# Move of the casts, group-step planes and window presets from GpSimd to ScalarE, and of the dst group starts to VectorE

A Trainium2 kernel in raw Bass, reviewed for correctness before it was run.

## The reference

~~~python
import numpy as np
import jax
import jax.numpy as jnp
def _softmax(x, axis=-1):
    return jax.nn.softmax(x, axis=axis)
def _gelu(x):
    return jax.nn.gelu(x, approximate=True)
def _silu(x):
    return jax.nn.silu(x)
def _sigmoid(x):
    return jax.nn.sigmoid(x)
def _layernorm(x, axis=-1, eps=1e-05):
    m = jnp.mean(x, axis=axis, keepdims=True)
    v = jnp.var(x, axis=axis, keepdims=True)
    return (x - m) / jnp.sqrt(v + eps)
def _scatter_add(tgt, idx, src, axis=0):
    return tgt.at[idx].add(src)
def _segment_sum(src, seg, n):
    return jax.ops.segment_sum(src, seg, n)
kernel_name = 'mk_gnn_preln_d2_gnn_r64_59b6d0'
def setup_inputs(seed: int=0):
    np.random.seed(seed)
    _w = jnp.asarray
    def _rec_inputs():
        import jax
        import jax.numpy as jnp
        _gk = jax.random.key(seed)
        x = -0.000202 + 1 * jax.random.normal(jax.random.fold_in(_gk, 1), (100000, 64), jnp.float32)
        src = jax.random.randint(jax.random.fold_in(_gk, 2), (50000,), 0, 100000, jnp.int32)
        dst = jax.random.randint(jax.random.fold_in(_gk, 3), (50000,), 0, 100000, jnp.int32)
        _o = jnp.argsort(dst, stable=True)
        src = src[_o]
        dst = dst[_o]
        edge_attr_32 = -5.16925e-05 + 1.00005 * jax.random.normal(jax.random.fold_in(_gk, 13), (50000, 32), jnp.float32)
        return (x, src, dst, edge_attr_32)
    x, src, dst, edge_attr_32 = _rec_inputs()
    def _L0_gnn_setup():
        import jax, jax.numpy as jnp
        import numpy as np
        N_NODES = 100000
        N_EDGES = 50000
        EDGE_OUT = 32
        HID = 128
        NODE_OUT = 64
        N_GRAPHS = 16
        key = jax.random.key(seed)
        ks = jax.random.split(key, 9)
        x = jax.random.normal(ks[0], (N_NODES, 64), dtype=jnp.float32)
        edge_index = jax.random.randint(ks[1], (2, N_EDGES), 0, N_NODES, dtype=jnp.int64)
        edge_attr = jax.random.normal(ks[2], (N_EDGES, EDGE_OUT), dtype=jnp.float32)
        u = jax.random.normal(ks[3], (N_GRAPHS, 1), dtype=jnp.float32)
        batch = jnp.sort(jax.random.randint(ks[4], (N_NODES,), 0, N_GRAPHS, dtype=jnp.int64))
        d_in = 3 * EDGE_OUT + 1
        W1 = jax.random.normal(ks[5], (d_in, HID), dtype=jnp.float32) / np.sqrt(d_in)
        b1 = jnp.zeros((HID,), dtype=jnp.float32)
        W2 = jax.random.normal(ks[6], (HID, NODE_OUT), dtype=jnp.float32) / np.sqrt(HID)
        b2 = jnp.zeros((NODE_OUT,), dtype=jnp.float32)
        return {'x': x, 'edge_index': edge_index, 'edge_attr': edge_attr, 'u': u, 'batch': batch, 'W1': W1, 'b1': b1, 'W2': W2, 'b2': b2}
    _L0_gnn_all = _L0_gnn_setup()
    _L0_gnn_in = {k: v for k, v in _L0_gnn_all.items() if k in ('u', 'W1', 'b1', 'W2', 'b2')}
    del _L0_gnn_all
    def _L1_gnn_setup():
        import jax, jax.numpy as jnp
        import numpy as np
        N_NODES = 100000
        key = jax.random.key(seed)
        k1, k2, k3, k4, k5 = jax.random.split(key, 5)
        feat = jax.random.normal(k1, (N_NODES, 64), dtype=jnp.float32)
        W = jax.random.normal(k2, (64, 64), dtype=jnp.float32) * 0.125
        b = jax.random.normal(k3, (64,), dtype=jnp.float32) * 0.01
        E = 25000
        src = jax.random.randint(k4, (E,), 0, N_NODES, dtype=jnp.int32)
        dst = jax.random.randint(k5, (E,), 0, N_NODES, dtype=jnp.int32)
        return {'feat': feat, 'W': W, 'b': b, 'src': src, 'dst': dst}
    _L1_gnn_all = _L1_gnn_setup()
    _L1_gnn_in = {k: v for k, v in _L1_gnn_all.items() if k in ('W', 'b')}
    del _L1_gnn_all
    return {'x': x, 'src': src, 'dst': dst, 'edge_attr_32': edge_attr_32, 'L0_gnn_u': _L0_gnn_in['u'], 'L0_gnn_W1': _L0_gnn_in['W1'], 'L0_gnn_b1': _L0_gnn_in['b1'], 'L0_gnn_W2': _L0_gnn_in['W2'], 'L0_gnn_b2': _L0_gnn_in['b2'], 'L1_gnn_W': _L1_gnn_in['W'], 'L1_gnn_b': _L1_gnn_in['b']}
def reference(x, src, dst, edge_attr_32, L0_gnn_u, L0_gnn_W1, L0_gnn_b1, L0_gnn_W2, L0_gnn_b2, L1_gnn_W, L1_gnn_b):
    import jax
    import jax.numpy as jnp
    def _L0_gnn_ref(x, edge_index, edge_attr, u, batch, W1, b1, W2, b2):
        import jax, jax.numpy as jnp
        import numpy as np
        N_NODES = 100000
        N_EDGES = 50000
        EDGE_OUT = 32
        HID = 128
        NODE_OUT = 64
        N_GRAPHS = 16
        N = x.shape[0]
        row = edge_index[0]
        seg_sum = jax.ops.segment_sum(edge_attr, row, num_segments=N)
        seg_max = jax.ops.segment_max(edge_attr, row, num_segments=N)
        cnt = jax.ops.segment_sum(jnp.ones((edge_attr.shape[0], 1), edge_attr.dtype), row, num_segments=N)
        seg_mean = seg_sum / jnp.maximum(cnt, 1.0)
        seg_max = jnp.where(cnt > 0, seg_max, 0.0)
        h = jnp.concatenate([seg_sum, seg_max, seg_mean, u[batch]], axis=1)
        h = jax.nn.relu(h @ W1 + b1)
        return h @ W2 + b2
    def _L1_gnn_ref(feat, W, b, src, dst):
        import jax, jax.numpy as jnp
        import numpy as np
        N_NODES = 100000
        agg = jax.ops.segment_sum(feat[src], dst, num_segments=feat.shape[0])
        h = agg @ W.T + b
        return jax.nn.relu(h)
    edge_index = jnp.stack([src, dst])
    batch0 = jnp.zeros((100000,), jnp.int32)
    h = jnp.maximum(_layernorm(x, axis=-1), 0.0)
    x = x + _L0_gnn_ref(h, edge_index, edge_attr_32, L0_gnn_u, batch0, L0_gnn_W1, L0_gnn_b1, L0_gnn_W2, L0_gnn_b2)
    h = jnp.maximum(_layernorm(x, axis=-1), 0.0)
    x = x + _L1_gnn_ref(h, L1_gnn_W, L1_gnn_b, src, dst)
    return x
_drawn_inputs = setup_inputs
def setup_inputs(seed=0):
    import zlib
    import numpy as np
    out = dict(_drawn_inputs(seed))
    spreads = {'L0_gnn_b1': (0.0, 0.1), 'L0_gnn_b2': (0.0, 0.1)}
    factors = {'L1_gnn_b': 8.0}
    for name, (base, spread) in spreads.items():
        noise = np.random.default_rng([zlib.crc32(name.encode()), seed]).standard_normal(out[name].shape)
        drawn = base * np.exp(spread * noise) if base else spread * noise
        out[name] = jnp.asarray(drawn.astype(out[name].dtype))
    for name, factor in factors.items():
        out[name] = (out[name] * factor).astype(out[name].dtype)
    return out
~~~

## The kernel before

This version passed the check below.

Parts that the change does not touch are left out, as marked.

~~~python
from contextlib import ExitStack
import concourse.bass as bass
from concourse import mybir
F32 = mybir.dt.float32
I32 = mybir.dt.int32
U32 = mybir.dt.uint32
BF16 = mybir.dt.bfloat16
F16 = mybir.dt.float16
ALU = mybir.AluOpType
ACT = mybir.ActivationFunctionType
AX = mybir.AxisListType
P = 128
N = 100000
E = 50000
FE = 32
D = 64
HID = 128
EPS = 1e-5
COLS = 512
POS = P * COLS
BT = 4
BLK = BT * P
BLOCKS = -(-E // BLK)
PAIRS = BLOCKS // 2
STEP = 1024
UNIT = 128
PER = 8
WP = 112
CONST = (126, 127)
AHEAD = 2
REC = 66
KEY = 64
GROUPS = 800
SPAN = 12
LAST = BLOCKS * PER
PAD = GROUPS * UNIT
DUMMY = STEP
ROWS = BLOCKS * STEP + DUMMY
HALF_E = E // 2
LOW = 15
SPLIT = 507 * P
LOW_TOP = SPLIT + 255
HIGH_ADD = 2 ** 16 + 256 - SPLIT
BIG = 3.4028e38
XRING = 8
HRING = 2
RRING = 4
WRING = 4
ORING = 3
SRC_REC, SRC_WIN, SRC_HOT, SRC_EXP, SRC_ADD, SRC_PUT = 1, 4, 6, 7, 8, 10
DST_TAKE, DST_CONV, DST_REC, DST_WIN, DST_HOT, DST_EXP, DST_ADD, DST_PUT = 2, 3, 4, 8, 10, 11, 12, 14
# ... lines 52 to 57 left out
def build(nc, x, src, dst, edge_attr, u, W1, b1, W2, b2, W, b, out):
    T = nc.dram_tensor("node_table", [ROWS, D], F32).ap()
    rows_src = nc.dram_tensor("rows_src", [3, POS], F32).ap()
    rows_dst = nc.dram_tensor("rows_dst", [1, POS], F32).ap()
    recs = [nc.dram_tensor(f"records{s}", [(BLOCKS + 1) * BLK, REC], F32).ap() for s in range(2)]
    with ExitStack() as ctx:
        def sb(name, shape, dt=F32):
            return ctx.enter_context(nc.sbuf_tensor(name, shape, dt))
        def ps(name, shape):
            return ctx.enter_context(nc.psum_tensor(name, shape, F32))
        def sem(name):
            return ctx.enter_context(nc.semaphore(name))
# ... lines 70 to 77 left out
        pos_f = sb("pos_f", [P, COLS])
        next_pos = sb("next_pos", [P, COLS])
        low_i = sb("low_i", [P, COLS], I32)
        dummy_f = sb("dummy_f", [P, COLS])
        prow_i = sb("prow_i", [P, P], I32)
        flip = sb("flip", [P, 7, P])
        psign_i = sb("psign_i", [P, 1], I32)
        psign = sb("psign", [P, 1])
        eps_t = sb("eps_t", [P, 1])
        shifted = sb("shifted", [P, P + 2])
        node_of = sb("node_of", [P, 2 * UNIT], BF16)
        base_i = sb("base_i", [P, GROUPS], I32)
        node_i16 = base_i[:, 0:2 * UNIT]
        base_f = sb("base_f", [P, GROUPS])
        group_of = sb("group_of", [P, GROUPS], F16)
        span_f = sb("span_f", [P, SPAN])
        limit_i = sb("limit_i", [1, GROUPS], I32)
        limit = sb("limit", [1, GROUPS])
        pad_rec = sb("pad_rec", [P, DUMMY // P * D])
        w1_s = sb("w1_s", [96, HID])
        w1u = sb("w1u", [P, 1])
        b1_s = sb("b1_s", [P, 1])
        u_s = sb("u_s", [P, 1])
        w2_s = sb("w2_s", [P, D])
        b2_bc = sb("b2_bc", [P, D])
# ... lines 103 to 195 left out
        s_v = sem("vector_step")
        s_src = sem("src_loaded")
        s_pad = sem("pads_set")
        s_dpad = sem("dst_pads_set")
        s_dstl = sem("dst_loaded")
        s_dplane = sem("dst_planes")
        s_dturn = sem("dst_turned")
        s_dcols = sem("dst_columns")
        s_bound = sem("bounds_made")
        s_signs = sem("signs_summed")
        s_above = sem("above_made")
        s_near = sem("dst_starts_read")
        s_rows1 = sem("dst_starts_checked")
        s_base = sem("starts_summed")
        s_wrong = sem("wrong_counted")
        s_wsum = sem("wrong_summed")
        s_fast = sem("choice_made")
        table_ok = sem("table_ok")
        s_tail = sem("tail_filled")
        s_tt = two("to_turn")
        s_pt = two("pe_turned")
        s_pw = sem("pe_weights")
        s_flip = sem("flips_counted")
        s_keys = sem("keys_made")
        s_gi = sem("gather_indices_ready")
# ... lines 221 to 285 left out
        def _(sp):
# ... lines 287 to 303 left out
            sp.dma_start(wb_s[D:D + 1, :], as_row(b)).then_inc(s_w, 16)
            sp.wait_ge(s_dpad, 1)
            full = E // COLS
            for t, a in ((dn_i, dst), (ds_i, src)):
                sp.dma_start(t[0:full, :], as_rows(a[0:full * COLS])).then_inc(s_dstl, 16)
                sp.dma_start(t[full:full + 1, 0:E - full * COLS], as_row(a[full * COLS:E])).then_inc(s_dstl, 16)
            sp.dma_start(pair[0:full - 1, :], as_rows(dst[COLS - 1:COLS - 1 + (full - 1) * COLS])[:, 0:2]).then_inc(s_dstl, 16)
            sp.dma_start(pair[full - 1:full, :], as_row(dst[full * COLS - 1:full * COLS + 1])).then_inc(s_dstl, 16)
            sp.wait_ge(s_const, 1)
            for s in range(2):
                sp.dma_start(recs[s][BLOCKS * BLK:, :].rearrange("(p t) r -> p (t r)", t=BT), pad_rec[:, 0:BT * REC]).then_inc(s_tail, 16)
            for t in (T, out):
                sp.dma_start(t[BLOCKS * STEP:ROWS, :].rearrange("(p c) d -> p (c d)", p=P), pad_rec[:, :]).then_inc(s_tail, 16)
# ... lines 317 to 323 left out
            def windows(side, m):
# ... lines 325 to 333 left out
                for q in range(PER // 2):
                    if side == 0:
                        sp.dma_start(win[g % WRING][0:WP, 2 * q:2 * q + 2, :],
                                     recs[side][bass.ds(at[2 * q], 2 * WP), :].rearrange("(a p) r -> p a r", a=2)).then_inc(win_in[g % WRING], 16)
                    else:
                        sp.dma_start(win[g % WRING][0:WP, q, :], recs[side][bass.ds(at[q], WP), :]).then_inc(win_in[g % WRING], 16)
            def load_dense(side, k, table):
                if k >= 2 or side == 1:
                    sp.wait_ge(added, BLOCKS * side + max(2 * k - 2, 0))
                if side == 0 and k == PAIRS - 1:
                    sp.dma_start(din[k % 2][:, 0, :], x[STEP * 2 * k:STEP * (2 * k + 1), :].rearrange("(p t) d -> p (t d)", p=P)).then_inc(d_in[side][k % 2], 16)
# ... lines 345 to 350 left out
            for k in range(2):
                for r in range(3):
                    sp.dma_start(c_rows[k][FE * r:FE * (r + 1), :],
                                 rows_src[r, 2 * BLK * k:2 * BLK * (k + 1)].partition_broadcast(FE)).then_inc(rows_in[k], 16)
            for n in range(BLOCKS + SRC_PUT + 2):
                if n == SRC_WIN:
                    sp.wait_ge(s_preset, WRING)
                    sp.wait_ge(s_tail, 64)
                    sp.wait_ge(s_start, 1)
# ... lines 360 to 379 left out
            with sp.Else():
# ... lines 381 to 395 left out
                def load_records(side):
                    with nc.sync.Fori(0, BLOCKS) as n:
                        sp.dma_start(rec[0][:, :, 0:D], recs[side][bass.ds(BLK * n, BLK), 0:D].rearrange("(p t) d -> p t d", t=BT)).then_inc(g_row_in[side], 16)
                        sp.wait_ge(g_sent[side], 16 * BT * (n + 1))
                        sp.sem_inc(sp_steps, 1)
# ... lines 401 to 415 left out
                with nc.sync.Fori(0, BLOCKS) as n:
                    sp.dma_start(c_rows[0][0:D, 0:BLK], rows_dst[0, bass.ds(BLK * n, BLK)].partition_broadcast(D)).then_inc(g_c, 16)
                    sp.wait_ge(g_rec, n + 1)
                    sp.dma_start(recs[1][bass.ds(BLK * n, BLK), 0:D].rearrange("(p t) d -> p t d", t=BT), whole[:, :, :]).then_inc(g_stored, 16)
                    sp.wait_ge(g_stored, 16 * (n + 1))
                    sp.sem_inc(sp_steps, 1)
                load_records(1)
        @block.gpsimd
        def _(pool):
# ... lines 425 to 427 left out
                step[0] += 1
                ins.then_inc(s_pool, 1)
                pool.wait_ge(s_pool, step[0])
            link(g.iota(pos_i[:, :], [[1, COLS]], base=0, channel_multiplier=COLS))
            link(g.iota(psign_i[:, :], [[1, 1]], base=0, channel_multiplier=1))
            link(g.iota(prow_i[:, :], [[1, P]], base=0, channel_multiplier=0))
            for m in range(7):
                g.iota(flip[:, m, :].bitcast(I32), [[2 ** (6 - m), P]], base=64, channel_multiplier=0).then_inc(s_flip, 1)
            pool.wait_ge(s_flip, 7)
            link(g.memset(dn_i[:, :], PAD))
            g.memset(ds_i[:, :], 0).then_inc(s_dpad, 1)
            pool.wait_ge(s_dpad, 1)
            pool.wait_ge(s_keys, 1)
            link(g.iota(node_i16[:, :], [[1, 2 * UNIT]], base=0, channel_multiplier=0))
            link(g.tensor_copy(node_of[:, :], node_i16[:, :]))
            link(g.iota(base_i[:, :], [[UNIT, GROUPS]], base=0, channel_multiplier=0))
            link(g.tensor_copy(base_f[:, :], base_i[:, :]))
            link(g.iota(limit_i[:, :], [[BLK, GROUPS // PER], [0, PER]], base=(AHEAD + 1) * BLK - 2 * WP, channel_multiplier=0))
            link(g.tensor_copy(limit[:, :], limit_i[:, :]))
            link(g.iota(base_i[:, :], [[1, GROUPS]], base=0, channel_multiplier=0))
            link(g.tensor_copy(group_of[:, :], base_i[:, :]))
            link(g.tensor_scalar(span_f[:, :], prow_i[:, 0:SPAN], 0.5, None, ALU.add))
            link(g.memset(eps_t[:, :], EPS))
            link(g.memset(one[:, :], 1.0))
            link(g.memset(one_b[:, :], 1.0))
            link(g.memset(wrong[:, :], 0.0))
            link(g.memset(pad_rec[:, :], -1.0))
            link(g.memset(gagg[D:D + 1, :], 1.0))
            link(g.memset(wd[:, :, :], 0.0))
            for t in rec:
                link(g.memset(t[:, :, :], 0.0))
            link(g.memset(ident[:, :], 0.0))
            link(g.memset(less[:, 0:1], 0.0))
            g.affine_select(out=ident[:, :], in_=ident[:, :], compare_op=ALU.not_equal, fill=1.0, base=0,
                                 pattern=[[-1, P]], channel_multiplier=1).then_inc(s_const, 1)
            pool.wait_ge(s_const, 1)
            link(g.memset(shifted[:, :], 0.0))
            link(g.affine_select(out=shifted[:, :], in_=shifted[:, :], compare_op=ALU.not_equal, fill=1.0, base=1,
                                 pattern=[[-1, P + 2]], channel_multiplier=1))
            pool.wait_ge(s_dstl, 96)
            link(g.tensor_copy(dn_f[:, :], dn_i[:, :]))
            g.tensor_copy(ds_f[:, :], ds_i[:, :]).then_inc(s_dplane, 1)
            pool.wait_ge(s_dplane, 1)
            pool.wait_ge(s_bound, 1)
            for k in range(SPAN):
                link(g.tensor_scalar(above[:, k, :], group_of[:, :], bound_u[:, k:k + 1], None, ALU.is_gt))
            pool.wait_ge(s_signs, SPAN)
            link(g.tensor_scalar(less[:, 1:SPAN + 1], signs[:, :], 0.5, COLS / 2, ALU.mult, ALU.add))
            g.tensor_tensor(in_group[:, :], less[:, 1:SPAN + 1], less[:, 0:SPAN], ALU.subtract).then_inc(s_above, 1)
            pool.wait_ge(s_near, 1)
            link(g.tensor_tensor(over2[:, :], limit[:, :], start_f[:, :], ALU.subtract))
            link(g.tensor_scalar(over[:, :], over2[:, :], 0.0, None, ALU.max))
            link(g.tensor_tensor(over[:, :], limit[:, :], over[:, :], ALU.subtract))
            link(g.tensor_copy(start_row[1][:, :], over[:, :]))
            link(g.tensor_scalar(over2[:, :], over2[:, :], 0.0, None, ALU.is_lt))
            link(g.tensor_tensor(over[:, 0:LAST], start_f[:, 1:LAST + 1], start_f[:, 0:LAST], ALU.subtract))
            link(g.tensor_scalar(over[:, 0:LAST], over[:, 0:LAST], float(WP), None, ALU.is_gt))
            g.tensor_tensor(over[:, 0:LAST], over[:, 0:LAST], over2[:, 0:LAST], ALU.add).then_inc(s_rows1, 1)
            pool.wait_ge(s_wts, 1)
            for t in hot0:
                link(g.memset(t[96:P, :, :, :], 0.0))
                link(g.tensor_copy(t[96:P, :, 0:2, :], ident[96:P, CONST[0]:CONST[0] + 1].unsqueeze(2).unsqueeze(3).to_broadcast([P - 96, PER // 2, 2, UNIT])))
            for r, t in enumerate(win):
                link(g.memset(t[96:P, :, :], 0.0))
                g.tensor_copy(t[96:P, :, 0:D], added_rows[96:P, :].unsqueeze(1).to_broadcast([P - 96, PER, D])).then_inc(s_preset, 1)
                pool.wait_ge(s_preset, r + 1)
            def gather_attr(n):
                if n >= XRING:
                    pool.wait_ge(turned, n - XRING + 1)
                for t in range(BT):
                    g.indirect_dma_start(
                        out=xa[n % XRING][:, t, 0:FE], out_offset=None, in_=edge_attr,
                        in_offset=bass.IndirectOffsetOnAxis(ap=gi[0][:, BT * n + t:BT * n + t + 1], axis=0)).then_inc(gathered[n % XRING], 16)
            def gather_x(n):
                k = BLOCKS + n
                if n < XRING:
                    pool.wait_ge(turned, k - XRING + 1)
                else:
# ... lines 506 to 516 left out
            for r, t in enumerate(hot1):
                g.tensor_copy(t[96:P, :, :], ident[96:P, CONST[1]:CONST[1] + 1].unsqueeze(2).to_broadcast([P - 96, PER, UNIT])).then_inc(s_preset1, 1)
                pool.wait_ge(s_preset1, r + 1)
            pool.wait_ge(s_fast, 1)
# ... lines 521 to 550 left out
        @block.scalar
        def _(act):
            s = nc.scalar
            def count_below(plane):
                for k in range(SPAN):
                    last = s.activation(sign_out[:, :], plane[:, :], ACT.Sign, bias=bound[:, k:k + 1], scale=-1.0,
                                        accum_out=signs[:, k:k + 1])
                    last.then_inc(s_signs, 1)
                    signs_n[0] += 1
                    if k < SPAN - 1:
                        act.wait_ge(s_signs, signs_n[0])
            signs_n = [0]
            act.wait_ge(s_dplane, 1)
            act.wait_ge(s_bound, 1)
            count_below(dn_f)
            act.wait_ge(s_dturn, 1)
            for to, of in ((gi[1], p_z[0]), (rn[1], p_z[1])):
                last = s.copy(to[:, :].rearrange("c (n t) -> c t n", t=BT), of[:, :].rearrange("c (t n) -> c t n", n=P))
            last.then_inc(s_dcols, 1)
            act.wait_ge(s_base, 1)
            for h, row in enumerate(p_s[1]):
                last = s.copy(start_f[:, 400 * h:400 * (h + 1)], row[0:1, 0:400])
            last.then_inc(s_near, 1)
            act.wait_ge(s_wts, 1)
            def scale_attr(n):
                act.wait_ge(gathered[n % XRING], 16 * BT * (n // XRING + 1))
                for t in range(BT):
                    last = s.activation(xa[n % XRING][:, t, FE:2 * FE], xa[n % XRING][:, t, 0:FE], ACT.Copy,
                                        scale=share[:, BT * n + t:BT * n + t + 1])
                last.then_inc(scaled, 1)
            def upper_windows(m):
                g = BLOCKS + m
                starts = start_row[1][0:1, PER * m + PER // 2:PER * (m + 1)]
                _, at = nc.values_load_multi_w_load_instructions(starts, engines=[mybir.EngineType.Activation], min_val=0, max_val=E,
                                                                 skip_runtime_bounds_check_because="each start is a count of rows, lowered to its limit on the chip")
                for n in range(AHEAD + 1) if m == 0 else [min(m + AHEAD, BLOCKS - 1)]:
                    stored = BLOCKS + n
                    act.wait_ge(rec_out[stored % RRING], 16 * (stored // RRING + 1))
                act.wait_ge(expanded, g - WRING + 1)
                for q in range(PER // 2):
                    s.dma_start(win[g % WRING][0:WP, PER // 2 + q, :], recs[1][bass.ds(at[q], WP), :]).then_inc(win_in[g % WRING], 16)
            def load_rows(k):
                act.wait_ge(feats_ok, 2 * k - 2)
                for r in range(3):
                    s.dma_start(c_rows[k % 2][FE * r:FE * (r + 1), :],
                                rows_src[r, 2 * BLK * k:2 * BLK * (k + 1)].partition_broadcast(FE)).then_inc(rows_in[k % 2], 16)
            def hidden(n):
                act.wait_ge(z_ok, n + 1)
                if n >= 2:
                    act.wait_ge(m_ok, n - 1)
                s.activation(hid[n % 2][:, :].rearrange("p (t n) -> p n t", n=P), p_z[n % 2][:, :].rearrange("p (n t) -> p n t", t=BT),
                             ACT.Relu, bias=bias_z[:, :]).then_inc(hid_ok, 1)
            def record(side, n):
                k = BLOCKS * side + n
# ... lines 605 to 607 left out
                s.copy(rec[k % RRING][:, :, KEY], rn[side][:, BT * n:BT * (n + 1)])
                s.copy(rec[k % RRING][:, :, 0:D], delta(k)).then_inc(copied, 1)
            def store_rec(side, n):
                k = BLOCKS * side + n
# ... lines 612 to 628 left out
            for n in range(BLOCKS + SRC_REC):
# ... lines 630 to 635 left out
                if n == 3:
                    act.wait_ge(s_base, 2)
                    for h, row in enumerate(p_s[0]):
                        last = s.copy(start_f[:, 400 * h:400 * (h + 1)], row[0:1, 0:400])
                    last.then_inc(s_near, 1)
                if valid(n - SRC_REC):
                    record(0, n - SRC_REC)
                    store_rec(0, n - SRC_REC)
            def deviation(n):
                act.wait_ge(var_ok, n + 1)
                s.activation(sd[n % 2][:, :], mv[n % 2][:, :, 1], ACT.Sqrt, bias=eps_t[:, :]).then_inc(sd_ok, 1)
            def normalize(n):
                k = BLOCKS + n
# ... lines 649 to 655 left out
            def take_turned(n):
                act.wait_ge(ht_ok, n + 1)
                if n >= 2:
                    act.wait_ge(m_ok, BLOCKS + n - 1)
                s.copy(agg[n % 2][:, :], p_g[n % 2][:, 0:2 * P]).then_inc(hts_ok, 1)
            act.wait_ge(s_fast, 1)
            with act.If(act.value_load(fast[0:1, 0:1], min_val=0, max_val=1)):
# ... lines 663 to 674 left out
            with act.Else():
                with s.Fori(0, BLOCKS) as n:
                    act.wait_ge(g_var, n + 1)
                    s.activation(sd[0][:, :], mv[0][:, :, 1], ACT.Sqrt, bias=eps_t[:, :]).then_inc(g_sd, 1)
                    act.wait_ge(g_norm, n + 1)
                    for t in range(BT):
# ... lines 681 to 684 left out
        def _(dve):
# ... lines 686 to 702 left out
            def row_of_empty():
                dve.wait_ge(s_w, 192)
                link(v.scalar_tensor_tensor(bias_z[:, :], w1u[:, :], u_s[:, 0:1], b1_s[:, :], ALU.mult, ALU.add))
                v.tensor_scalar(r0[:, :], bias_z[:, :].to_broadcast([P, P]), 0.0, None, ALU.max).then_inc(s_r0, 1)
                v.tensor_scalar(relub[:, :], b_bc[:, :], 0.0, None, ALU.max)
            def weights_turned():
# ... lines 709 to 730 left out
            def constant_rows():
                link(v.tensor_scalar(part_f[1][:, :], c_bc[:, :], ident[:, CONST[0]:CONST[0] + 1], None, ALU.mult))
                link(v.scalar_tensor_tensor(added_rows[:, :], b_bc[:, :], ident[:, CONST[1]:CONST[1] + 1], part_f[1][:, :], ALU.mult, ALU.add))
                v.tensor_copy(rowmax[:, :], eps_t[:, :]).then_inc(s_wts, 1)
            def bounds(first_node_i):
                link(v.tensor_scalar(low_node_i[:, 0:1], first_node_i, 7, None, ALU.logical_shift_right))
                link(v.tensor_copy(low_node[:, :], low_node_i[:, 0:1]))
                link(v.tensor_scalar(bound_u[:, :], span_f[:, :], low_node[:, 0:1], None, ALU.add))
                v.tensor_scalar(bound[:, :], bound_u[:, :], float(UNIT), UNIT / 2 - 0.5, ALU.mult, ALU.add).then_inc(s_bound, 1)
            def rows_above():
                for k in range(SPAN):
                    v.tensor_scalar(above[:, k, :], group_of[:, :], bound_u[:, k:k + 1], None, ALU.is_gt)
                dve.wait_ge(s_signs, SPAN * 2)
                link(v.tensor_scalar(less[:, 1:SPAN + 1], signs[:, :], 0.5, COLS / 2, ALU.mult, ALU.add))
                v.tensor_tensor(in_group[:, :], less[:, 1:SPAN + 1], less[:, 0:SPAN], ALU.subtract).then_inc(s_above, 1)
            def group_starts():
                last = LAST
                dve.wait_ge(s_near, 2)
                v.tensor_tensor(start_row[0][:, :], start_f[:, :], limit[:, :], ALU.min).then_inc(s_start, 1)
                link(v.scalar_tensor_tensor(over2[:, 0:last], start_f[:, 0:last], float(WP), limit[:, 1:last + 1], ALU.add, ALU.min))
                link(v.tensor_tensor(over[:, 0:last], start_f[:, 1:last + 1], over2[:, 0:last], ALU.is_gt))
                v.reduce_sum(wrong[0:1, 0:1], over[:, 0:last], AX.X)
                link(v.tensor_scalar(wrong[0:1, 4:5], start_f[:, last:last + 1], float(E), None, ALU.not_equal))
            def beside_turn(t):
                if t == 0:
                    dve.wait_ge(s_const, 1)
                    dve.wait_ge(s_dstl, 96)
                    bounds(dn_i[:, 0:1])
                elif t == 1:
                    dve.wait_ge(s_dplane, 1)
                    link(v.tensor_tensor(ends[:, 1:COLS], dn_f[:, 1:COLS], dn_f[:, 0:COLS - 1], ALU.is_lt))
                elif t == 3:
                    link(v.reduce_sum(wrong[:, 2:3], ends[:, 1:COLS], AX.X))
                elif t == 6:
                    full = E // COLS
                    v.tensor_tensor(wrong[0:full, 3:4], pair[0:full, 1:2], pair[0:full, 0:1], ALU.is_lt)
                elif t == 4:
                    halves_first()
                elif t == 5:
                    row_of_empty()
                elif t == 7:
                    weights_turned()
                elif t == 8:
                    constant_c()
                elif t == 9:
                    constant_rows()
                elif t == 11:
                    positions()
                elif t == 13:
                    dve.wait_ge(s_rows1, 1)
                    v.reduce_sum(wrong[0:1, 1:2], over[:, 0:LAST], AX.X)
                    v.tensor_scalar(wrong[0:1, 5:6], start_f[:, LAST:LAST + 1], float(E), None, ALU.not_equal)
            def permute(tile, up, down):
                v.tensor_scalar(tm[:, :].bitcast(I32), tile[:, :], 2 ** down - 1, up, ALU.bitwise_and, ALU.logical_shift_left)
                link(v.tensor_scalar(td[:, :].bitcast(I32), tile[:, :], down, 2 ** up - 1, ALU.logical_shift_right, ALU.bitwise_and))
                link(v.scalar_tensor_tensor(tile[:, :], tile[:, :], -1024, tm[:, :].bitcast(I32), ALU.bitwise_and, ALU.bitwise_or))
                link(v.tensor_tensor(tile[:, :], tile[:, :], td[:, :].bitcast(I32), ALU.bitwise_or))
            def encode():
                v.tensor_scalar(td[:, :], node_i[:, :], 2.0, float(HIGH_ADD - LOW_TOP), ALU.mult, ALU.add)
                link(v.tensor_scalar(ka[:, :], node_i[:, :], -1.0, float(LOW_TOP), ALU.mult, ALU.add))
                link(v.scalar_tensor_tensor(tm[:, :], node_i[:, :], float(SPLIT), td[:, :], ALU.is_ge, ALU.mult))
                link(v.tensor_tensor(kb[:, :].bitcast(I32), ka[:, :], tm[:, :], ALU.add))
                link(v.scalar_tensor_tensor(ka[:, :].bitcast(I32), kb[:, :].bitcast(I32), LOW, low_i[:, :], ALU.logical_shift_left, ALU.bitwise_or))
                link(v.tensor_scalar(kb[:, :], ka[:, :], psign[:, :], None, ALU.mult))
# ... lines 795 to 800 left out
            def sort(to_turn, turned_by, beside=lambda t: None):
# ... lines 802 to 819 left out
                def exchange_halves(d, of=None, half_of=None, last=False, turned_next=False):
# ... lines 821 to 831 left out
                    step[0] += 1
                    v.tensor_tensor(apart, hlo, hhi, ALU.subtract).then_inc(s_v, 1)
                    v.tensor_tensor(to_lo, lo, hi, ALU.max)
                    v.tensor_tensor(to_hi, lo, hi, ALU.min)
# ... lines 836 to 873 left out
            def decode(side):
                link(v.tensor_scalar(srcs_i[:, :], sorted_in[:, :].bitcast(I32), 2 ** LOW - 1, None, ALU.bitwise_and))
                link(v.scalar_tensor_tensor(gidx_f[:, :], half_a[:, :], float(HALF_E), srcs_i[:, :], ALU.mult, ALU.add))
                v.tensor_scalar(gidx_f[:, :], gidx_f[:, :], float(E - 1), None, ALU.min).then_inc(s_tt[side], 1)
                link(v.tensor_scalar(node_i[:, :].bitcast(U32), sorted_in[:, :].bitcast(U32), LOW, None, ALU.logical_shift_right))
                v.tensor_scalar(nodef[:, :], node_i[:, :], -1.0, float(LOW_TOP), ALU.mult, ALU.add)
# ... lines 880 to 887 left out
            def prepare(side, ka, kb):
# ... lines 889 to 893 left out
                if side == 0:
                    link(v.scalar_tensor_tensor(kb[:, :], tm[:, :], 0.5, pos_f[:, :], ALU.is_lt, ALU.mult))
                    v.reduce_max(rowmax[:, :], kb[:, :], AX.X).then_inc(s_tt[side], 1)
                    v.memset(pmax[:, 0:1], 0.0)
                    link(v.tensor_scalar(td[:, :], tm[:, :], 2.0, -1.0, ALU.mult, ALU.add))
# ... lines 899 to 901 left out
                    v.tensor_tensor_scan(pmax[0:1, 1:P + 1], row_f[0:1, 0:P], row_f[0:1, 0:P], 0.0,
                                         ALU.max, ALU.max).then_inc(s_tt[side], 1)
                v.tensor_tensor(ends[:, 0:COLS - 1], nodef[:, 0:COLS - 1], nodef[:, 1:COLS], ALU.not_equal)
                link(v.tensor_tensor(ends[:, COLS - 1:COLS], nodef[:, COLS - 1:COLS], side_in[:, 1:2], ALU.not_equal))
# ... lines 906 to 932 left out
            def scans(n):
# ... lines 934 to 944 left out
                v.tensor_tensor_scan(f[64:96, :], c[64:96, at:at + BLK], p_g[n % 2][0:32, :], first[64:96],
                                     ALU.min, ALU.max).then_inc(feats_ok, 1)
            def relative(side, m):
                k = BLOCKS * side + m
                dve.wait_ge(win_in[k % WRING], win_count(k))
                if side == 0:
                    v.tensor_tensor(rel[k % 2][0:WP, :].rearrange("p (q a) -> p q a", a=2),
                                    win[k % WRING][0:WP, :, KEY].rearrange("p (q a) -> p q a", a=2),
                                    base_f[0:WP, PER * m:PER * (m + 1):2].unsqueeze(2).to_broadcast([WP, PER // 2, 2]),
                                    ALU.subtract).then_inc(rel_ok, 1)
                else:
                    v.tensor_tensor(rel[k % 2][0:WP, :], win[k % WRING][0:WP, :, KEY], base_f[0:WP, PER * m:PER * (m + 1)],
                                    ALU.subtract).then_inc(rel_ok, 1)
            def onehots(side, m):
                k = BLOCKS * side + m
# ... lines 960 to 965 left out
                if side == 1:
                    v.tensor_tensor(hot1[m % HRING][0:WP, :, :], nodes[0:WP, 0:UNIT].unsqueeze(1).to_broadcast([WP, PER, UNIT]),
                                    near.unsqueeze(2).to_broadcast([WP, PER, UNIT]), ALU.is_equal).then_inc(hot_ok, 1)
                    return
                hot, near = hot0[m % HRING], near.rearrange("p (q a) -> p q a", a=2)
                v.tensor_tensor(hot[0:WP, :, 0:2, :].rearrange("p q s n -> p q (s n)"), nodes[0:WP, :].unsqueeze(1).to_broadcast([WP, PER // 2, 2 * UNIT]),
                                near[:, :, 0].unsqueeze(2).to_broadcast([WP, PER // 2, 2 * UNIT]), ALU.is_equal)
                v.tensor_tensor(hot[0:WP, :, 2, :], nodes[0:WP, UNIT:2 * UNIT].unsqueeze(1).to_broadcast([WP, PER // 2, UNIT]),
                                near[:, :, 1].unsqueeze(2).to_broadcast([WP, PER // 2, UNIT]), ALU.is_equal).then_inc(hot_ok, 1)
            def add_dense(side, m):
                k, pair_, b_ = BLOCKS * side + m, m // 2, m % 2
# ... lines 977 to 984 left out
                else:
                    ins = v.scalar_tensor_tensor(dout[pair_ % ORING][:, b_, :], to[:, :], 0.0, din[pair_ % 2][:, b_, :], ALU.max, ALU.add)
                ins.then_inc(added, 1)
            link(v.tensor_copy(nodes, node_of[:, :]))
            for n in range(BLOCKS + SRC_ADD):
                if valid(n):
                    scans(n)
                if valid(n - SRC_ADD):
                    add_dense(0, n - SRC_ADD)
                if valid(n - SRC_HOT):
                    relative(0, n - SRC_HOT)
                    onehots(0, n - SRC_HOT)
                if n == 1:
                    rows_above()
                if n == 3:
                    group_starts()
                    v.reduce_sum(wrong1[:, :], wrong[:, :], AX.X).then_inc(s_wrong, 1)
                if n == 5:
                    dve.wait_ge(s_wsum, 1)
                    v.tensor_scalar(fast[:, :], p_u[0:1, COLS - 1:COLS], 0.0, None, ALU.is_equal).then_inc(s_fast, 1)
            dve.wait_ge(table_ok, 1)
            dve.wait_ge(s_fast, 1)
            links = step[0]
            with dve.If(dve.value_load(fast[0:1, 0:1], min_val=0, max_val=1)):
                def moments(n):
# ... lines 1010 to 1037 left out
            with dve.Else():
                step[0] = links
                dve.wait_ge(s_col, 2)
                def dense(side, row):
                    def step(n, parts=1):
                        dve.wait_ge(g_dense_in[side], 16 * (n + parts))
                        v.tensor_tensor(dout[0][:, 0, :].rearrange("p (q d) -> p q d", d=D),
                                        din[0][:, 0, :].rearrange("p (q d) -> p q d", d=D),
                                        row[:, :].unsqueeze(1).to_broadcast([P, 2 * BT, D]), ALU.add).then_inc(g_dense_ok[side], 1)
                        dve.wait_ge(g_dense_out[side], 16 * (n + 1))
                        v.tensor_copy(rowmax[:, :], eps_t[:, :])
# ... lines 1049 to 1071 left out
                with v.Fori(0, BLOCKS) as n:
# ... lines 1073 to 1091 left out
                    dve.wait_ge(g_agg, n + 1)
                    v.tensor_copy(carry[0:D, :], gagg[0:D, BLK - 1:BLK]).then_inc(g_carry, 1)
                    dve.wait_ge(g_y, n + 1)
                    v.scalar_tensor_tensor(whole[:, :, :], p_m[0][:, 0:BT * D].rearrange("p (t d) -> p t d", d=D), 0.0,
                                           relub[:, :].unsqueeze(1).to_broadcast([P, BT, D]),
                                           ALU.max, ALU.subtract).then_inc(g_rec, 1)
                    dve.wait_ge(g_stored, 16 * (n + 1))
                    v.tensor_copy(rowmax[:, :], eps_t[:, :])
# ... lines 1100 to 1103 left out
        def _(pe):
# ... lines 1105 to 1115 left out
            def sum_starts(side, nth):
                pe.wait_ge(s_above, nth)
                for h, row in enumerate(p_s[side]):
                    for k in range(SPAN):
# ... lines 1120 to 1122 left out
            def sort_turns(to_turn, turned_by, between):
                for t, which in enumerate(turn_from):
# ... lines 1125 to 1129 left out
                    between(t)
            pe.wait_ge(s_dplane, 1)
            turn_columns(p_z[0], ds_f)
            turn_columns(p_z[1], dn_f).then_inc(s_dturn, 1)
            def between_turns(t):
                if t == 7:
                    sum_starts(1, 1)
                elif t == 5:
                    pe.wait_ge(s_r0, 1)
                    mm(p_g[0][:, 0:D], r0[:, :], w2_s[:, :], start=True, stop=True)
                    tr(p_g[1][:, 0:D], w_s[:, :], ident[0:D, 0:D]).then_inc(s_pw, 1)
            def index_turns(side):
                pe.wait_ge(s_tt[side], 15)
# ... lines 1143 to 1148 left out
            pe.wait_ge(s_tt[0], 17)
            tr(p_u[0:1, 0:P], rowmax[:, :], ident[:, :]).then_inc(s_pt[0], 1)
            pe.wait_ge(s_tt[0], 18)
            mm(p_u[:, 256:257], pmax[0:1, 0:P], one[0:1, 0:1], start=True, stop=True).then_inc(s_pt[0], 1)
# ... lines 1153 to 1157 left out
            turn_columns(p_g[1], spare).then_inc(s_pt[0], 1)
            pe.wait_ge(s_wts, 1)
            pe.wait_ge(s_dcols, 1)
            def keep_busy(bank):
# ... lines 1162 to 1184 left out
            def expand(side, m):
# ... lines 1186 to 1188 left out
                if side == 1 or m >= 2:
                    pe.wait_ge(added, max(k - len(ring) + 1, BLOCKS * side))
                    if side == 0:
                        keep_busy(to)
# ... lines 1193 to 1220 left out
            with pe.If(pe.value_load(fast[0:1, 0:1], min_val=0, max_val=1)):
# ... lines 1222 to 1228 left out
                def conv(n):
                    k = BLOCKS + n
                    pe.wait_ge(hts_ok, n + 1)
                    pe.wait_ge(copied, max(k - 1, BLOCKS))
                    for h in range(2):
                        last = mm(p_d[1][n % 2][:, P * h:P * (h + 1)], agg[n % 2][:, P * h:P * (h + 1)], wd[:, :, :].rearrange("p t d -> p (t d)"),
# ... lines 1235 to 1259 left out
_INS = ['x', 'src', 'dst', 'edge_attr_32', 'L0_gnn_u', 'L0_gnn_W1', 'L0_gnn_b1', 'L0_gnn_W2', 'L0_gnn_b2',
        'L1_gnn_W', 'L1_gnn_b']
def kernel(**inputs):
# ... lines 1263 to 1268 left out
    for name in _INS:
        a = _np.ascontiguousarray(inputs[name])
        arrays[f"in_{name}_dram"] = a
        args.append(nc.dram_tensor(f"in_{name}_dram", a.shape, _mybir.dt.from_np(a.dtype), kind="ExternalInput").ap())
    args.append(nc.dram_tensor("out_dram", (ROWS, D), _mybir.dt.float32, kind="ExternalOutput").ap())
# ... lines 1274 to 1277 left out
~~~

## The change

The change relieves GpSimd, which did a long chain of small dependent operations beside the sort. For `group_of`, `node_of`, `limit` and `base_f`, GpSimd now makes only the two integer ramps. ScalarE turns them into `group_of`, `node_of`, `limit` and `base_f`, casts the dst and src planes, builds `above` with a Sign pass and a Relu pass, and presets the constant rows of `hot0` and `win`. The check and clamp of the dst group starts move to VectorE at the first trip of the src loop, next to the matching src code.

~~~diff
--- before.py
+++ after.py
@@ -86,9 +86,8 @@
         eps_t = sb("eps_t", [P, 1])
         shifted = sb("shifted", [P, P + 2])
         node_of = sb("node_of", [P, 2 * UNIT], BF16)
         base_i = sb("base_i", [P, GROUPS], I32)
-        node_i16 = base_i[:, 0:2 * UNIT]
         base_f = sb("base_f", [P, GROUPS])
         group_of = sb("group_of", [P, GROUPS], F16)
         span_f = sb("span_f", [P, SPAN])
         limit_i = sb("limit_i", [1, GROUPS], I32)
@@ -204,9 +203,13 @@
         s_bound = sem("bounds_made")
         s_signs = sem("signs_summed")
         s_above = sem("above_made")
         s_near = sem("dst_starts_read")
-        s_rows1 = sem("dst_starts_checked")
+        s_numbers = sem("numbers_counted")
+        s_cast = sem("numbers_cast")
+        s_dcast = sem("dst_nodes_cast")
+        s_steps = sem("steps_above_dst")
+        s_hot0 = sem("src_onehots_preset")
         s_base = sem("starts_summed")
         s_wrong = sem("wrong_counted")
         s_wsum = sem("wrong_summed")
         s_fast = sem("choice_made")
@@ -436,17 +439,13 @@
             pool.wait_ge(s_flip, 7)
             link(g.memset(dn_i[:, :], PAD))
             g.memset(ds_i[:, :], 0).then_inc(s_dpad, 1)
             pool.wait_ge(s_dpad, 1)
+            g.iota(base_i[:, :], [[1, GROUPS]], base=0, channel_multiplier=0).then_inc(s_numbers, 1)
+            pool.wait_ge(s_numbers, 1)
+            g.iota(limit_i[:, :], [[BLK, GROUPS // PER], [0, PER]], base=(AHEAD + 1) * BLK - 2 * WP, channel_multiplier=0).then_inc(s_numbers, 1)
+            pool.wait_ge(s_numbers, 2)
             pool.wait_ge(s_keys, 1)
-            link(g.iota(node_i16[:, :], [[1, 2 * UNIT]], base=0, channel_multiplier=0))
-            link(g.tensor_copy(node_of[:, :], node_i16[:, :]))
-            link(g.iota(base_i[:, :], [[UNIT, GROUPS]], base=0, channel_multiplier=0))
-            link(g.tensor_copy(base_f[:, :], base_i[:, :]))
-            link(g.iota(limit_i[:, :], [[BLK, GROUPS // PER], [0, PER]], base=(AHEAD + 1) * BLK - 2 * WP, channel_multiplier=0))
-            link(g.tensor_copy(limit[:, :], limit_i[:, :]))
-            link(g.iota(base_i[:, :], [[1, GROUPS]], base=0, channel_multiplier=0))
-            link(g.tensor_copy(group_of[:, :], base_i[:, :]))
             link(g.tensor_scalar(span_f[:, :], prow_i[:, 0:SPAN], 0.5, None, ALU.add))
             link(g.memset(eps_t[:, :], EPS))
             link(g.memset(one[:, :], 1.0))
             link(g.memset(one_b[:, :], 1.0))
@@ -463,35 +462,14 @@
             pool.wait_ge(s_const, 1)
             link(g.memset(shifted[:, :], 0.0))
             link(g.affine_select(out=shifted[:, :], in_=shifted[:, :], compare_op=ALU.not_equal, fill=1.0, base=1,
                                  pattern=[[-1, P + 2]], channel_multiplier=1))
-            pool.wait_ge(s_dstl, 96)
-            link(g.tensor_copy(dn_f[:, :], dn_i[:, :]))
-            g.tensor_copy(ds_f[:, :], ds_i[:, :]).then_inc(s_dplane, 1)
-            pool.wait_ge(s_dplane, 1)
             pool.wait_ge(s_bound, 1)
-            for k in range(SPAN):
-                link(g.tensor_scalar(above[:, k, :], group_of[:, :], bound_u[:, k:k + 1], None, ALU.is_gt))
             pool.wait_ge(s_signs, SPAN)
             link(g.tensor_scalar(less[:, 1:SPAN + 1], signs[:, :], 0.5, COLS / 2, ALU.mult, ALU.add))
-            g.tensor_tensor(in_group[:, :], less[:, 1:SPAN + 1], less[:, 0:SPAN], ALU.subtract).then_inc(s_above, 1)
-            pool.wait_ge(s_near, 1)
-            link(g.tensor_tensor(over2[:, :], limit[:, :], start_f[:, :], ALU.subtract))
-            link(g.tensor_scalar(over[:, :], over2[:, :], 0.0, None, ALU.max))
-            link(g.tensor_tensor(over[:, :], limit[:, :], over[:, :], ALU.subtract))
-            link(g.tensor_copy(start_row[1][:, :], over[:, :]))
-            link(g.tensor_scalar(over2[:, :], over2[:, :], 0.0, None, ALU.is_lt))
-            link(g.tensor_tensor(over[:, 0:LAST], start_f[:, 1:LAST + 1], start_f[:, 0:LAST], ALU.subtract))
-            link(g.tensor_scalar(over[:, 0:LAST], over[:, 0:LAST], float(WP), None, ALU.is_gt))
-            g.tensor_tensor(over[:, 0:LAST], over[:, 0:LAST], over2[:, 0:LAST], ALU.add).then_inc(s_rows1, 1)
-            pool.wait_ge(s_wts, 1)
-            for t in hot0:
-                link(g.memset(t[96:P, :, :, :], 0.0))
-                link(g.tensor_copy(t[96:P, :, 0:2, :], ident[96:P, CONST[0]:CONST[0] + 1].unsqueeze(2).unsqueeze(3).to_broadcast([P - 96, PER // 2, 2, UNIT])))
-            for r, t in enumerate(win):
-                link(g.memset(t[96:P, :, :], 0.0))
-                g.tensor_copy(t[96:P, :, 0:D], added_rows[96:P, :].unsqueeze(1).to_broadcast([P - 96, PER, D])).then_inc(s_preset, 1)
-                pool.wait_ge(s_preset, r + 1)
+            link(g.tensor_tensor(in_group[:, :], less[:, 1:SPAN + 1], less[:, 0:SPAN], ALU.subtract))
+            pool.wait_ge(s_steps, 2 * SPAN)
+            pool.sem_inc(s_above, 1)
             def gather_attr(n):
                 if n >= XRING:
                     pool.wait_ge(turned, n - XRING + 1)
                 for t in range(BT):
@@ -559,11 +537,27 @@
                     signs_n[0] += 1
                     if k < SPAN - 1:
                         act.wait_ge(s_signs, signs_n[0])
             signs_n = [0]
-            act.wait_ge(s_dplane, 1)
+            act.wait_ge(s_numbers, 2)
+            s.copy(group_of[:, :], base_i[:, :]).then_inc(s_cast, 1)
+            act.wait_ge(s_dpad, 1)
+            act.wait_ge(s_dstl, 96)
+            s.copy(dn_f[:, :], dn_i[:, :]).then_inc(s_dcast, 1)
+            s.copy(ds_f[:, :], ds_i[:, :]).then_inc(s_dplane, 1)
+            act.wait_ge(s_dcast, 1)
             act.wait_ge(s_bound, 1)
             count_below(dn_f)
+            act.wait_ge(s_cast, 1)
+            for k in range(SPAN):
+                s.activation(above[:, k, :], group_of[:, :], ACT.Sign, bias=bound_u[:, k:k + 1], scale=-1.0).then_inc(s_steps, 1)
+            act.wait_ge(s_steps, SPAN)
+            for k in range(SPAN):
+                s.activation(above[:, k, :], above[:, k, :], ACT.Relu, scale=-1.0).then_inc(s_steps, 1)
+            s.copy(node_of[:, :], base_i[:, 0:2 * UNIT])
+            s.copy(limit[:, :], limit_i[:, :])
+            s.activation(base_f[:, :], base_i[:, :], ACT.Copy, scale=float(UNIT)).then_inc(s_cast, 1)
+            act.wait_ge(s_cast, 2)
             act.wait_ge(s_dturn, 1)
             for to, of in ((gi[1], p_z[0]), (rn[1], p_z[1])):
                 last = s.copy(to[:, :].rearrange("c (n t) -> c t n", t=BT), of[:, :].rearrange("c (t n) -> c t n", n=P))
             last.then_inc(s_dcols, 1)
@@ -571,8 +565,16 @@
             for h, row in enumerate(p_s[1]):
                 last = s.copy(start_f[:, 400 * h:400 * (h + 1)], row[0:1, 0:400])
             last.then_inc(s_near, 1)
             act.wait_ge(s_wts, 1)
+            for t in hot0:
+                s.copy(t[96:P, :, 0:2, :], ident[96:P, CONST[0]:CONST[0] + 1].unsqueeze(2).unsqueeze(3).to_broadcast([P - 96, PER // 2, 2, UNIT]))
+                last = s.copy(t[96:P, :, 2, :], ident[96:P, 0:1].unsqueeze(2).to_broadcast([P - 96, PER // 2, UNIT]))
+            last.then_inc(s_hot0, 1)
+            act.wait_ge(s_hot0, 1)
+            for r, t in enumerate(win):
+                s.copy(t[96:P, :, 0:D], added_rows[96:P, :].unsqueeze(1).to_broadcast([P - 96, PER, D])).then_inc(s_preset, 1)
+                act.wait_ge(s_preset, r + 1)
             def scale_attr(n):
                 act.wait_ge(gathered[n % XRING], 16 * BT * (n // XRING + 1))
                 for t in range(BT):
                     last = s.activation(xa[n % XRING][:, t, FE:2 * FE], xa[n % XRING][:, t, 0:FE], ACT.Copy,
@@ -742,8 +744,17 @@
                     v.tensor_scalar(above[:, k, :], group_of[:, :], bound_u[:, k:k + 1], None, ALU.is_gt)
                 dve.wait_ge(s_signs, SPAN * 2)
                 link(v.tensor_scalar(less[:, 1:SPAN + 1], signs[:, :], 0.5, COLS / 2, ALU.mult, ALU.add))
                 v.tensor_tensor(in_group[:, :], less[:, 1:SPAN + 1], less[:, 0:SPAN], ALU.subtract).then_inc(s_above, 1)
+            def dst_group_starts():
+                dve.wait_ge(s_near, 1)
+                dve.wait_ge(s_cast, 2)
+                v.tensor_tensor(start_row[1][:, :], start_f[:, :], limit[:, :], ALU.min)
+                v.tensor_tensor(over2[:, :], start_f[:, :], limit[:, :], ALU.is_gt)
+                link(v.tensor_tensor(over[:, 0:LAST], start_f[:, 1:LAST + 1], start_f[:, 0:LAST], ALU.subtract))
+                link(v.scalar_tensor_tensor(over[:, 0:LAST], over[:, 0:LAST], float(WP), over2[:, 0:LAST], ALU.is_gt, ALU.add))
+                link(v.reduce_sum(wrong[0:1, 1:2], over[:, 0:LAST], AX.X))
+                link(v.tensor_scalar(wrong[0:1, 5:6], start_f[:, LAST:LAST + 1], float(E), None, ALU.not_equal))
             def group_starts():
                 last = LAST
                 dve.wait_ge(s_near, 2)
                 v.tensor_tensor(start_row[0][:, :], start_f[:, :], limit[:, :], ALU.min).then_inc(s_start, 1)
@@ -756,9 +767,9 @@
                     dve.wait_ge(s_const, 1)
                     dve.wait_ge(s_dstl, 96)
                     bounds(dn_i[:, 0:1])
                 elif t == 1:
-                    dve.wait_ge(s_dplane, 1)
+                    dve.wait_ge(s_dcast, 1)
                     link(v.tensor_tensor(ends[:, 1:COLS], dn_f[:, 1:COLS], dn_f[:, 0:COLS - 1], ALU.is_lt))
                 elif t == 3:
                     link(v.reduce_sum(wrong[:, 2:3], ends[:, 1:COLS], AX.X))
                 elif t == 6:
@@ -775,12 +786,8 @@
                 elif t == 9:
                     constant_rows()
                 elif t == 11:
                     positions()
-                elif t == 13:
-                    dve.wait_ge(s_rows1, 1)
-                    v.reduce_sum(wrong[0:1, 1:2], over[:, 0:LAST], AX.X)
-                    v.tensor_scalar(wrong[0:1, 5:6], start_f[:, LAST:LAST + 1], float(E), None, ALU.not_equal)
             def permute(tile, up, down):
                 v.tensor_scalar(tm[:, :].bitcast(I32), tile[:, :], 2 ** down - 1, up, ALU.bitwise_and, ALU.logical_shift_left)
                 link(v.tensor_scalar(td[:, :].bitcast(I32), tile[:, :], down, 2 ** up - 1, ALU.logical_shift_right, ALU.bitwise_and))
                 link(v.scalar_tensor_tensor(tile[:, :], tile[:, :], -1024, tm[:, :].bitcast(I32), ALU.bitwise_and, ALU.bitwise_or))
@@ -993,8 +1000,10 @@
                     add_dense(0, n - SRC_ADD)
                 if valid(n - SRC_HOT):
                     relative(0, n - SRC_HOT)
                     onehots(0, n - SRC_HOT)
+                if n == 0:
+                    dst_group_starts()
                 if n == 1:
                     rows_above()
                 if n == 3:
                     group_starts()
~~~

## The check

The check is the build for the chip, then a run in the instruction-level simulator with its race detector on. The run must end, and the outputs must be finite and agree with the reference within bounds. The ways it can end:

A. it passes
B. a data race: two accesses to the same memory (SBUF, PSUM or DRAM) that nothing orders, a PSUM bank conflict among them
C. a semaphore race: a wait that different increments can meet, or an increment or clear that is not ordered with a wait and can change what the wait sees
D. deadlock or hang: instructions wait on each other for ever, whether the build finds the cycle, the simulator stops, or the run times out
E. NaN or inf turns up in an output or on the way
F. wrong values: finite, but they differ from the reference by more than the check allows
G. a read of memory that was never written or still holds another tile's data, or an access out of bounds
H. the build refuses the kernel: no space, an operand or instruction that the hardware rules do not allow, or a check of the builder such as low-precision accumulation
I. the chip stops the program with an error

## The review, before the run

**Least trusted: `node_of`.** Its writer is now ScalarE: `s.copy(node_of[:, :], base_i[:, 0:2 * UNIT])`, issued after the 24 increments of `s_steps`. The first release after it is the `base_f` activation, which takes `s_cast` to 2. Its reader is VectorE: `link(v.tensor_copy(nodes, node_of[:, :]))`, which stands before `for n in range(BLOCKS + SRC_ADD)`.

VectorE's only visible `dve.wait_ge(s_cast, 2)` is inside `dst_group_starts()`, called at `n == 0` after `scans(0)`. That is later than the read.

Other routes from ScalarE to that read:
- `s_dcast` covers ScalarE's work only through the `dn_f` copy, which is far earlier.
- `s_steps` 24 goes through GpSimd's `s_above`, PE turn 7 and later turns to VectorE. It covers the last Relu, and the `node_of` copy follows that Relu.
- `s_dcols` is awaited by PE, but only after `turn_columns(p_g[1], spare).then_inc(s_pt[0], 1)`. VectorE's last turn wait therefore does not carry it.
- `s_near` is first awaited by VectorE in `dst_group_starts`. `s_preset` goes to SP.

Before the change GpSimd wrote `node_of` ahead of its `s_const` increment, and VectorE awaited `s_const` at turn 0. That edge is gone. The removed wait on `s_rows1` at turn 13 would also have carried it. The copy probably lands long before the read in time, so values would be right, but no visible semaphore orders the pair. Only an unshown VectorE or PE wait on later ScalarE work could close this.

**Second doubt:** ScalarE writes `dn_f` and `ds_f` without the old `s_keys` wait. Their allocations are not shown, so sharing with sort scratch cannot be excluded.

**Checked and found sound**
- `limit`, `base_f`: VectorE reads follow the `s_cast` 2 wait at `n == 0`.
- `group_of`: ScalarE awaits `s_cast` 1. VectorE's use in `rows_above` is at `n == 1`.
- `above`: bounds are integers plus 0.5, so Sign gives only ±1 and Relu of the negation gives 1 exactly where the group exceeds the bound. ScalarE waits for 12 before the in-place pass. GpSimd waits for 24 before `pool.sem_inc(s_above, 1)`.
- `in_group`: `link` finishes it before that increment.
- `s_numbers` gets two increments and is awaited at 2. `s_cast` gets two, both from ScalarE. `s_above` still gets one from GpSimd and a later one from VectorE, the second ordered behind PE's first wait.
- `start_f`: VectorE reads at `n == 0`. ScalarE overwrites only after `s_base` 2, which follows `rows_above` and `s_above` 2.
- `start_row[1]`: written at `n == 0`, used after `s_fast` at `n == 5`.
- `over`, `over2`: the linked subtraction also retires the `over2` write. The combined operation gives (difference > 112) plus (start > limit), as before.
- `hot0`: slots 0 and 1 get column 126. Slot 2 gets `ident` column 0, which is zero on partitions 96 to 127. Ordering runs `s_hot0`, `s_preset`, SP's window loads, `win_in`, VectorE.
- `win`: columns 64 and 65 of partitions 112 to 127 are no longer set. `relative` reads the key only on partitions 0 to 111, and the expand output of 8 × 64 columns needs only columns 0 to 63.
- `gi[1]`: GpSimd loses `s_near`, but `gather_x` awaits `turned`, which follows ScalarE's work.
- Numerics: 0 to 255 is exact in bf16, 0 to 799 in fp16, and 799 × 128 in fp32.
- Deadlock: ScalarE's new waits need only GpSimd's first ramps, the SP loads and VectorE's `bounds`. None depends back on a later ScalarE step.
- Build: Sign, Copy and Relu are already used on ScalarE. Int32 input and the default Relu bias are small risks.

A 0.27, B 0.61, C 0.02, D 0.02, E 0.01, F 0.02, G 0.02, H 0.03, I 0.00.

Forecast: B

## The result

The version failed with a data race.

~~~text
RaceCondition: Single-core race (core 0)
READ(node_of) without proper synchronization with prior op WRITE(node_of) which is Activation instruction #40, but this READ is only synchronized with Activation instructions through #39.
Prior Instruction I-10287 : ACT TensorCopy out=[dt.bfloat16@node_of_set:[[256, 128], [1, 256]]] in=[dt.int32@base_i_set:[[800, 128], [1, 256]]] 
Current Instruction I-17338 : DVE TensorCopy wait:S[vector_step]>=223 out=[dt.float32@p_m1_set:[[512, 128], [1, 256]]] in=[dt.bfloat16@node_of_set:[[256, 128], [1, 256]]]  update:S[vector_step]++1
~~~

## The repair

A later version passed the same check. Against the failing version:

~~~diff
--- before.py
+++ after.py
@@ -986,18 +986,20 @@
                     dve.wait_ge(d_in[side][pair_ % 2], 16 * (pair_ // 2 + 1) + (16 if side == 0 and pair_ == PAIRS - 1 else 0))
                     if pair_ >= ORING:
                         dve.wait_ge(d_out[side][pair_ % ORING], 16 * (pair_ // ORING))
                 to = p_e[side][m % len(p_e[side])]
                 if side == 0:
                     ins = v.tensor_tensor(dout[pair_ % ORING][:, b_, :], to[:, :], din[pair_ % 2][:, b_, :], ALU.add)
                 else:
                     ins = v.scalar_tensor_tensor(dout[pair_ % ORING][:, b_, :], to[:, :], 0.0, din[pair_ % 2][:, b_, :], ALU.max, ALU.add)
                 ins.then_inc(added, 1)
+            dve.wait_ge(s_cast, 2)
+            dve.wait_ge(s_near, 1)
             link(v.tensor_copy(nodes, node_of[:, :]))
             for n in range(BLOCKS + SRC_ADD):
                 if valid(n):
                     scans(n)
                 if valid(n - SRC_ADD):
                     add_dense(0, n - SRC_ADD)
                 if valid(n - SRC_HOT):
                     relative(0, n - SRC_HOT)
                     onehots(0, n - SRC_HOT)
~~~

## Why

The fault is a lost order between ScalarE's write of `node_of` and VectorE's read of it. The change moved the writer to ScalarE: `s.copy(node_of[:, :], base_i[:, 0:2 * UNIT])`. That copy carries no increment. The first increment behind it in ScalarE's order belongs to the `base_f` activation, which ends in `.then_inc(s_cast, 1)` and brings `s_cast` to 2.

The reader is `link(v.tensor_copy(nodes, node_of[:, :]))`, before the src loop. VectorE's only `dve.wait_ge(s_cast, 2)` sat in `dst_group_starts()`, called at `n == 0` after `scans(0)`. The wait existed but stood behind the read.

The tool's numbers can be counted out from the ScalarE block:

- The copy to `group_of` is Activation instruction 1; `dn_f` and `ds_f` are 2 and 3.
- `count_below(dn_f)` issues `SPAN` = 12 instructions: 4 to 15.
- The 12 Sign passes into `above` are 16 to 27; the 12 Relu passes are 28 to 39.
- The copy to `node_of` is 40.

This matches "Activation instruction #40" and "only synchronized with Activation instructions through #39". Number 39 is the last Relu, which brings `s_steps` to 24.

The edge that reaches VectorE therefore fits this route. GpSimd waits `pool.wait_ge(s_steps, 2 * SPAN)` and raises `s_above`, PE waits for it in `sum_starts(1, 1)` at turn 7, and later PE turns release VectorE. The route ends one instruction short of the write. The reading instruction's printed wait, `S[vector_step]>=223`, is on VectorE's own step counter and says nothing about ScalarE.

Before the change, GpSimd wrote `node_of` ahead of the `affine_select` that raises `s_const`, and VectorE awaited `s_const` in `beside_turn(0)`. It also awaited `s_rows1` at turn 13. Once the writer had moved, `s_const` no longer covered the write, and the `s_rows1` wait was removed altogether.

The repair adds two lines before the read. `dve.wait_ge(s_cast, 2)` is met only after the `base_f` activation has finished. It stands behind instruction 40 in ScalarE's queue, which a skill page describes as strict FIFO. That puts a real edge between write and read, so it is a cure and does not merely quiet the checker. The later wait of the same kind in `dst_group_starts()` is now redundant.

`dve.wait_ge(s_near, 1)` would also order the pair, since the first `s_near` increment stands still later on ScalarE. For `node_of` one of the two waits should be enough; neither was run alone.

The `s_near` wait may have its own purpose. The message shows that `nodes` lies in `p_m1_set`, which by its name and its row of 512 elements is a PSUM bank, and the first `s_near` increment ends ScalarE's read of `p_s[1]`. If those share storage or a bank, overwriting it needs that wait, and the old `s_rows1` chain had supplied the order. The definitions of `p_s` and `nodes` are in lines left out, so this is not settled. The failing run stopped at `node_of` and does not show whether a second race stood behind it.

The repair leaves the other new ScalarE work as it was. Since the later version passes with only these waits added, dropping the `s_keys` wait before `dn_f` and `ds_f` are written was not a fault under this check.

## On a chip

The hazard exists on a chip too: the skill's architecture overview says engines are independent processors that only semaphores order, so an early VectorE read could take old contents of `node_of`, and the one-hots built from `nodes` could then be wrong. By the code, the copy is issued right after the last Relu while VectorE still has the turns after PE's turn 7 to go through, so the write probably lands first; no chip run is shown.

## The review in hindsight

The review was right on letter and place. The deciding step was to list ScalarE releases that could have reached VectorE by the time it reads `node_of` and to ask which instruction each one covers. Its sentence "It covers the last Relu, and the `node_of` copy follows that Relu" is the tool's #39 against #40. It also noticed that `dve.wait_ge(s_cast, 2)` stood in a function called after the read, and that the old `s_const` edge went away with the move.

Its second doubt, over `dn_f` and `ds_f` without `s_keys`, did not hold: the repair leaves that as it was, and the later version passes.

## What to carry to other kernels

When a write moves to another engine, look up every reader of that buffer and find the edge that ordered it before; an incidental wait such as one on a constants semaphore may have done it. A wait in the reader's own program does nothing for a read that comes before it there, so check its position as well as its existence. For a chain through several engines, count which instruction of the writer the last increment covers: here it ended one instruction short.
